# A change to a kernel

A Trainium2 kernel in raw Bass for eight cores. Each change is traced through the code before it is run; then its result is given, and at the end why.

## The inputs

From the reference program:

~~~python
kernel_name = 'mk_seq_preln_d1_jaxref_1024_f5beac'
def setup_inputs(seed: int = 0):
    np.random.seed(seed)
    _w = jnp.asarray
    def _L0_attn_setup():
        import jax, jax.numpy as jnp
        import numpy as np
        HEADS = 16
        key = jax.random.key(seed)
        k0, k1, k2, k3 = jax.random.split(key, 4)
        B, S, E, D = (4, 2048, 1024, 64)
        return {'x': jax.random.normal(k0, (B, S, E), dtype=jnp.float32), 'Wq': jax.random.normal(k1, (E, D), dtype=jnp.float32) * E ** (-0.5), 'Wk': jax.random.normal(k2, (E, D), dtype=jnp.float32) * E ** (-0.5), 'Wv': jax.random.normal(k3, (E, D), dtype=jnp.float32) * E ** (-0.5)}
    _L0_attn_in = _L0_attn_setup()
    def _L0_ffn_setup():
        import jax, jax.numpy as jnp
        import numpy as np
        DIM = 1024
        def _reference_tuple_inner(x, W_r, W_k, W_v, mu_r, mu_k):
            B, T, C = x.shape
            x_prev = jnp.concatenate([jnp.zeros((B, 1, C), x.dtype), x[:, :-1, :]], axis=1)
            xr = mu_r * x + (1.0 - mu_r) * x_prev
            xk = mu_k * x + (1.0 - mu_k) * x_prev
            r = jax.nn.sigmoid(jnp.einsum('btc,dc->btd', xr, W_r))
            k = jnp.einsum('btc,dc->btd', xk, W_k)
            k_act = jnp.square(jax.nn.relu(k))
            out = r * jnp.einsum('btc,dc->btd', k_act, W_v)
            new_state = x[:, -1, :]
            return (out, new_state)
        key = jax.random.key(seed)
        ks = jax.random.split(key, 6)
        B, T, C = (8, 2048, DIM)
        x = jax.random.normal(ks[0], (B, T, C), dtype=jnp.float32)
        s = 1.0 / np.sqrt(C)
        W_r = jax.random.uniform(ks[1], (C, C), jnp.float32, -s, s)
        W_k = jax.random.uniform(ks[2], (C, C), jnp.float32, -s, s)
        W_v = jax.random.uniform(ks[3], (C, C), jnp.float32, -s, s)
        mu_r = jax.random.uniform(ks[4], (C,), jnp.float32)
        mu_k = jax.random.uniform(ks[5], (C,), jnp.float32)
        return {'x': x, 'W_r': W_r, 'W_k': W_k, 'W_v': W_v, 'mu_r': mu_r, 'mu_k': mu_k}
    _L0_ffn_in = _L0_ffn_setup()
    _d = {
        "L0_attn_x": _L0_attn_in["x"],
        "L0_attn_Wq": _L0_attn_in["Wq"],
        "L0_attn_Wk": _L0_attn_in["Wk"],
        "L0_attn_Wv": _L0_attn_in["Wv"],
        "L0_ffn_W_r": _L0_ffn_in["W_r"],
        "L0_ffn_W_k": _L0_ffn_in["W_k"],
        "L0_ffn_W_v": _L0_ffn_in["W_v"],
        "L0_ffn_mu_r": _L0_ffn_in["mu_r"],
        "L0_ffn_mu_k": _L0_ffn_in["mu_k"],
    }
    _x0 = _d["L0_attn_x"]
    _d["L0_attn_x"] = jax.random.normal(jax.random.fold_in(jax.random.key(seed), 1), (4, 4096, 1024), dtype=_x0.dtype)
    del _x0
    return _d
~~~

## The kernel

This version passes the check below. Parts that the changes do not touch are left out, as marked.

~~~python
import numpy as np
from contextlib import ExitStack
import concourse.bass as bass
import concourse.mybir as mybir
from concourse.bass_utils import run_bass_kernel_spmd
F32 = mybir.dt.float32
BF16 = mybir.dt.bfloat16
AF = mybir.ActivationFunctionType
ALU = mybir.AluOpType
AX = mybir.AxisListType
S = 4096
C = 1024
D = 64
CT = 8
KT = 32
TT = 32
TOWN = 16
EPS = 1e-5
RC = 1.0 / C
NPT = 8
NF2 = 20
FBLK = [1, 2, 3, 0]
LN2SEQ = [3] + list(range(4, 16)) + [0, 1, 2]
_PROGRAM_CACHE = {}
def unit_order():
    groups = [[], [], [], [], [], [], [], []]
    for kt in range(4):
        for n in range(4):
            groups[n].append((kt, 512 * n, 512))
    for kt in range(4, 8):
        groups[1].append((kt, 0, 1024))
    for kt in range(8, 12):
        groups[2].append((kt, 0, 1024))
    for kt in range(4, 12):
        groups[3].append((kt, 1024, 1024))
    for kt in range(12, 16):
        for i0 in (0, 1024):
            groups[3].append((kt, i0, 1024))
    for kt in range(16, 20):
        for i0 in (0, 1024):
            groups[4].append((kt, i0, 1024))
    for kt in range(16):
        groups[5].append((kt, 2048, 1024))
    for kt in range(16):
        groups[7].append((kt, 3072, 1024))
    for kt in range(16, 20):
        for i0 in (2048, 3072):
            groups[7].append((kt, i0, 1024))
    for kt in range(20, 32):
        for i0 in (0, 1024, 2048, 3072):
            groups[7].append((kt, i0, 1024))
    return groups
def build_program():
    nc = bass.Bass("TRN2", target_bir_lowering=False)
    x_in = nc.dram_tensor("x_in", [S, C], F32, kind="ExternalInput").ap()
    wqk_in = nc.dram_tensor("wqk_in", [128, 8 * 128], F32, kind="ExternalInput").ap()
    wv_in = nc.dram_tensor("wv_in", [128, 8 * D], F32, kind="ExternalInput").ap()
    wr_in = nc.dram_tensor("wr_in", [128, 8 * C], F32, kind="ExternalInput").ap()
    wk_in = nc.dram_tensor("wk_in", [128, 8 * C], F32, kind="ExternalInput").ap()
    wv2_in = nc.dram_tensor("wv2_in", [128, 8 * C], F32, kind="ExternalInput").ap()
    mu_in = nc.dram_tensor("mu_in", [128, 16], F32, kind="ExternalInput").ap()
    xh_in = nc.dram_tensor("xh_in", [128, 8], F32, kind="ExternalInput").ap()
    hmask_in = nc.dram_tensor("hmask_in", [128, 1], F32, kind="ExternalInput").ap()
    idsw_in = nc.dram_tensor("idsw_in", [128, 256], F32, kind="ExternalInput").ap()
    y_out = nc.dram_tensor("y_out", [2048, C], F32, kind="ExternalOutput").ap()
    groups = unit_order()
    units = [u for g in groups for u in g]
    NU = len(units)
# ... lines 69 to 75 left out
    for n, g in enumerate(groups):
        for u in g:
# ... lines 78 to 87 left out
            ps_after.append(cnt)
    f_of = [u % 2 if u < NF2 else (u - NF2 + 2) % 3 for u in range(NU)]
    f_prev = [max([p for p in range(u) if f_of[p] == f_of[u]], default=-1) for u in range(NU)]
    ctx = ExitStack()
    e = ctx.enter_context
    with ctx:
        idsw = e(nc.sbuf_tensor("idsw", [128, 256], BF16))
        identf = e(nc.sbuf_tensor("identf", [128, 128], F32))
        mu = e(nc.sbuf_tensor("mu", [128, 16], F32))
        hmask = e(nc.sbuf_tensor("hmask", [128, 1], F32))
        xh = e(nc.sbuf_tensor("xh", [128, 8], F32))
        onesf = e(nc.sbuf_tensor("onesf", [128, 128], F32))
        mhalf = e(nc.sbuf_tensor("mhalf", [128, 2], F32))
        dumb = e(nc.sbuf_tensor("dumb", [128, 4], F32))
        bnst = e(nc.sbuf_tensor("bnst", [128, 4, 12], F32))
        ag = e(nc.sbuf_tensor("ag", [128, TT, 2], F32))
        nmean = e(nc.sbuf_tensor("nmean", [128, TT], F32))
        vpe = e(nc.sbuf_tensor("vpe", [128, TT], F32))
        rstd = e(nc.sbuf_tensor("rstd", [128, TT], F32))
        so = e(nc.sbuf_tensor("so", [128, TOWN], F32))
        sp = e(nc.sbuf_tensor("sp", [128, TOWN], F32))
        mo = e(nc.sbuf_tensor("mo", [128, TOWN], F32))
        mean2 = e(nc.sbuf_tensor("mean2", [128, TOWN], F32))
        nmean2 = e(nc.sbuf_tensor("nmean2", [128, TOWN], F32))
        sm2 = e(nc.sbuf_tensor("sm2", [128, TOWN], F32))
        var2 = e(nc.sbuf_tensor("var2", [128, TOWN], F32))
        vpe2 = e(nc.sbuf_tensor("vpe2", [128, TOWN], F32))
        rstd2 = e(nc.sbuf_tensor("rstd2", [128, TOWN], F32))
        nmr2 = e(nc.sbuf_tensor("nmr2", [128, TOWN], F32))
        negm = e(nc.sbuf_tensor("negm", [128, KT], F32))
        ellp = e(nc.sbuf_tensor("ellp", [128, KT * 8], F32))
        ell = e(nc.sbuf_tensor("ell", [128, KT], F32))
        rell = e(nc.sbuf_tensor("rell", [128, KT], F32))
        hx = e(nc.sbuf_tensor("hx", [128, 16], F32))
        hs = e(nc.sbuf_tensor("hs", [128, 8], F32))
        hz = e(nc.sbuf_tensor("hz", [128, 8], F32))
        junkL = e(nc.sbuf_tensor("junkL", [128, 3, 1024 + KT], BF16))
        vs = e(nc.sbuf_tensor("vs", [128, KT * D], BF16))
        def opens(cms):
            return [cm.__enter__() for cm in cms]
        def closes(cms):
            for cm in reversed(cms):
                cm.__exit__(None, None, None)
        wqk_cm = [nc.sbuf_tensor("wqk", [128, 8, 128], BF16),
                  nc.sbuf_tensor("wv", [128, 8, D], BF16)]
        wqk, wv = opens(wqk_cm)
        closes(wqk_cm)
        xf_cm = [nc.sbuf_tensor("xf", [128, TOWN, D], F32)]
        xf, = [e(cm) for cm in xf_cm]
        p0_cm = [nc.sbuf_tensor("P0", [128, 16, 2048], BF16)]
        P0, = opens(p0_cm)
        closes(p0_cm)
        x1_cm = [nc.sbuf_tensor("x1", [128, TOWN, C], F32)]
        x1, = [e(cm) for cm in x1_cm]
        r1a_cm = [nc.sbuf_tensor("xst", [128, 8, C], F32),
                  nc.sbuf_tensor("zst", [128, 8, C], BF16),
                  nc.sbuf_tensor("zT", [128, 2, 8, 1024], BF16)]
        xst, zst, zT = opens(r1a_cm)
        closes(r1a_cm)
        r1b_cm = [nc.sbuf_tensor("wr", [128, 8, C], BF16),
                  nc.sbuf_tensor("wk", [128, 8, C], BF16),
                  nc.sbuf_tensor("wv2", [128, 8, C], BF16),
                  nc.sbuf_tensor("z1T", [128, 8, 1040], BF16),
                  nc.sbuf_tensor("xr", [128, 8, 512], BF16),
                  nc.sbuf_tensor("z1", [128, 2, C], BF16),
                  nc.sbuf_tensor("z1k", [128, C], BF16),
                  nc.sbuf_tensor("fill1", [128, 448], F32)]
        wr, wk, wv2, z1T, xr, z1, z1k, _f1 = [e(cm) for cm in r1b_cm]
        r2a_cm = [nc.sbuf_tensor("qk1", [128, S], BF16),
                  nc.sbuf_tensor("qk2", [128, S], BF16),
                  nc.sbuf_tensor("Prot", [128, 4, 2048], BF16),
                  nc.sbuf_tensor("junk", [128, 3, 1024], BF16),
                  nc.sbuf_tensor("vT", [128, 2, 512], BF16),
                  nc.sbuf_tensor("v_sb", [128, 4, 2, 4, D], BF16)]
        qk1, qk2, Prot, junk, vT, v_sb = opens(r2a_cm)
        closes(r2a_cm)
        r2b_cm = [nc.sbuf_tensor("dxk", [128, 2, 8, 512], BF16),
                  nc.sbuf_tensor("rr", [128, 4, C], BF16),
                  nc.sbuf_tensor("ka", [128, 8, 512], BF16),
                  nc.sbuf_tensor("tmp", [128, C], F32),
                  nc.sbuf_tensor("out_tok", [128, TOWN, D], F32),
                  nc.sbuf_tensor("rl", [128, 2, 1024], BF16)]
        dxk, rr, ka, tmp, out_tok, rl = [e(cm) for cm in r2b_cm]
        outT = tmp
        w8 = tmp[:, 0:512].rearrange("p (a d) -> p a d", d=D)
        F = [e(nc.psum_tensor(f"F{i}", [128, 1024], F32)) for i in range(2)]
        tx_cm = [nc.psum_tensor(f"tx{i}", [128, 8, 128], BF16) for i in range(2)]
        tx = opens(tx_cm)
        closes(tx_cm)
        F.append(e(nc.psum_tensor("F2", [128, 1024], F32)))
        tb_cm = [nc.psum_tensor(f"tb{i}", [128, 8, 128], BF16) for i in range(2)]
        tb = opens(tb_cm)
        closes(tb_cm)
        tf_cm = [nc.psum_tensor(f"tf{i}", [128, 512], F32) for i in range(2)]
        tf = opens(tf_cm)
        closes(tf_cm)
        acc = e(nc.psum_tensor("acc", [128, 1024], F32))
        sem = lambda name: e(nc.semaphore(name))
        D_ID = sem("D_ID")
        D_WQK = sem("D_WQK")
        D_WV = sem("D_WV")
        D_C = sem("D_C")
        D_X = [sem(f"D_X{s}") for s in range(8)]
        D_ZT = [sem(f"D_ZT{s}") for s in range(8)]
        D_R = [sem(f"D_R{t}") for t in range(TOWN)]
        D_WR = sem("D_WR")
        D_WK = sem("D_WK")
        D_WV2 = sem("D_WV2")
        D_T2 = [sem(f"D_T2{i}") for i in range(2)]
        D_Y = sem("D_Y")
        V_C = sem("V_C")
        V_ST = sem("V_ST")
        G_ST = sem("G_ST")
        G_Z = sem("G_Z")
        P_T = sem("P_T")
        A_T = sem("A_T")
        P_QK = sem("P_QK")
        V_QK = sem("V_QK")
        P_SW = sem("P_SW")
        V_SW = sem("V_SW")
        P_V = sem("P_V")
        V_V = sem("V_V")
        P_VT = sem("P_VT")
        V_VT = sem("V_VT")
        P_MX = sem("P_MX")
        V_MX = sem("V_MX")
        P_S = sem("P_S")
        A_EXP = sem("A_EXP")
        V_VS = sem("V_VS")
        P_O = sem("P_O")
        A_OT = sem("A_OT")
        V_OT = sem("V_OT")
        P_OTT = sem("P_OTT")
        A_TOK = sem("A_TOK")
        V_XF = sem("V_XF")
        V_X1 = sem("V_X1")
        V_ST2 = sem("V_ST2")
        R_ST2 = sem("R_ST2")
        V_NM = sem("V_NM")
        A_SD = sem("A_SD")
        A_Z1 = sem("A_Z1")
        P_T2 = sem("P_T2")
        A_T2 = sem("A_T2")
        G_C0 = sem("G_C0")
        V_D = sem("V_D")
        V_XR = sem("V_XR")
        V_XK = sem("V_XK")
        P_R = sem("P_R")
        A_SIG = sem("A_SIG")
        P_K = sem("P_K")
        A_RL = sem("A_RL")
        A_KA = sem("A_KA")
        P_F = sem("P_F")
        V_TMP = sem("V_TMP")
        V_Y = sem("V_Y")
        P_H = sem("P_H")
        V_H = sem("V_H")
        G_H = sem("G_H")
        block = e(nc.Block())
        def own_p(kt):
            return P0[:, kt, :] if kt < 16 else Prot[:, kt % 4, :]
        def vkt(kt):
            return v_sb[:, kt // 8, (kt // 4) % 2, kt % 4, :]
        c_blk = lambda q: 16 + 512 * (FBLK[q] % 2)
        xr_n = lambda q, j: min(j + 1, 3) if q == 0 else 2 * q + 2 + j // 2
        LN2GRP = [(3, 8), (8, 16), (0, 3)]
        ln2_grp = lambda t_: 0 if 3 <= t_ < 8 else 1 if t_ >= 8 else 2
        x1_n = lambda q, j: 2 + 4 * q + j
        NP2 = 5
        t2_n = lambda s: 16 * ((s - NP2) // 2 + 1)
        @block.sync
        def _(sy):
            def load_x(i):
                if i >= 8:
                    sy.wait_ge(G_Z, i - 7)
                sy.dma_start(out=xst[:, i % 8, :],
                             in_=x_in[i * 128:(i + 1) * 128, :]).then_inc(D_X[i % 8], 16)
            for i in range(8):
                load_x(i)
            sy.dma_start(out=identf[:, :], in_=idsw_in[:, 0:128]).then_inc(D_C, 16)
            sy.dma_start(out=mu[:, :], in_=mu_in).then_inc(D_C, 16)
            sy.dma_start(out=hmask[:, :], in_=hmask_in).then_inc(D_C, 16)
            sy.dma_start(out=xh[:, :], in_=xh_in).then_inc(D_C, 16)
            for i in range(TT):
                if i >= NPT:
                    sc = i // 8
                    sy.wait_ge(G_Z, i + 1)
                    if i % 8 == 0 and sc >= 2:
                        sy.wait_ge(P_QK, 2 * (sc - 2) + 2)
                        sy.wait_ge(P_V, 2 * (sc - 2) + 2)
                    sy.dma_start_transpose(
                        out=zT[:, sc % 2, :, (i % 8) * 128:(i % 8 + 1) * 128],
                        in_=zst[:, i % 8, :]).then_inc(D_ZT[i % 8], 16)
                if i + 8 < TT:
                    load_x(i + 8)
            for t_ in range(TOWN):
                sy.wait_ge(P_O, 4 * (t_ + 1))
                sy.dma_start(out=x1[:, t_, :],
                             in_=x_in[t_ * 128:(t_ + 1) * 128, :]).then_inc(D_R[t_], 16)
            for q in range(4):
                if q < 3:
                    for j in range(4):
                        s = x1_n(q + 1, j) - 1
                        t_ = LN2SEQ[s] if s < 16 else 3
                        c0 = 16 + 128 * (t_ % 8)
                        if s < 16:
                            sy.wait_ge(A_Z1, s + 1)
                        else:
                            sy.wait_ge(D_T2[s % 2], t2_n(s - 2))
                        sy.wait_ge(V_XK, q)
                        sy.dma_start_transpose(
                            out=z1T[:, :, c0:c0 + 128],
                            in_=z1[:, s % 2, :] if s < 16 else z1k[:, :]
                            ).then_inc(D_T2[s % 2], 16)
                for j in range(4):
                    t_ = 4 * FBLK[q] + j
                    for h in range(2 if 4 * q + j == 15 else 1):
                        cs = slice(512 * h, 512 * h + 512) if 4 * q + j == 15 else slice(0, C)
                        sy.wait_ge(V_Y, 4 * q + j + 1 + h)
                        sy.dma_start(out=y_out[t_ * 128:(t_ + 1) * 128, cs],
                                     in_=x1[:, t_, cs]).then_inc(D_Y, 16)
            sy.wait_ge(D_Y, 16 * (TOWN + 1))
        @block.gpsimd
        def _(g):
            g.dma_start(out=idsw[:, :], in_=idsw_in).then_inc(D_ID, 16)
            g.wait_ge(D_X[1], 16)
            g.dma_start(out=wqk[:, :, :].rearrange("p a b -> p (a b)"),
                        in_=wqk_in).then_inc(D_WQK, 16)
            g.wait_ge(V_C, 2)
            def scale(a, w, n):
                g.wait_ge(V_ST, 3 * (a + w))
                g.tensor_scalar(nmean[:, a:a + w], ag[:, a:a + w, 0], -1.0, None,
                                ALU.mult).then_inc(G_ST, 1)
                g.tensor_scalar(vpe[:, a:a + w], ag[:, a:a + w, 1], EPS, None,
                                ALU.add).then_inc(G_ST, 1)
                g.wait_ge(G_ST, 3 * n + 2)
                g.tensor_tensor(rstd[:, a:a + w], vpe[:, a:a + w],
                                bass.AP(mhalf, 0, [[2, 128], [0, w]]),
                                ALU.pow).then_inc(G_ST, 1)
                g.wait_ge(G_ST, 3 * n + 3)
            def apply(i):
                if NPT <= i - 8:
                    g.wait_ge(D_ZT[i % 8], 16 * (i // 8 - 1))
                elif i >= 8:
                    g.wait_ge(P_T, i - 7)
                g.tensor_scalar(zst[:, i % 8, :], xst[:, i % 8, :],
                                nmean[:, i:i + 1], rstd[:, i:i + 1],
                                ALU.add, ALU.mult).then_inc(G_Z, 1)
            for h in range(4):
                scale(2 * h, 2, h)
                apply(2 * h)
                apply(2 * h + 1)
                if h == 1:
                    g.dma_start(out=wv[:, :, :].rearrange("p a b -> p (a b)"),
                                in_=wv_in).then_inc(D_WV, 16)
            for n in range(2, 8):
                scale(4 * n, 4, n + 2)
                for i in range(4 * n, 4 * n + 4):
                    apply(i)
            g.wait_ge(G_Z, TT)
            for i in range(TT - 8, TT):
                g.wait_ge(D_ZT[i % 8], 16 * (i // 8))
            g.dma_start(out=wr[:, :, :].rearrange("p a b -> p (a b)"),
                        in_=wr_in).then_inc(D_WR, 16)
            g.dma_start(out=wk[:, :, :].rearrange("p a b -> p (a b)"),
                        in_=wk_in).then_inc(D_WK, 16)
            g.dma_start(out=wv2[:, :, :].rearrange("p a b -> p (a b)"),
                        in_=wv2_in).then_inc(D_WV2, 16)
            for i in (1, 2):
                a, b = LN2GRP[i]
                g.wait_ge(V_ST2, 11 * i + 11)
                g.wait_ge(R_ST2, i)
                g.tensor_tensor(rstd2[:, a:b], vpe2[:, a:b],
                                bass.AP(mhalf, 0, [[2, 128], [0, b - a]]),
                                ALU.pow).then_inc(R_ST2, 1)
            g.wait_ge(A_T2, 5)
            g.wait_ge(V_XK, 1)
            g.tensor_copy(z1T[:, :, 15:16], z1T[:, :, 1039:1040]).then_inc(G_C0, 1)
            g.wait_ge(V_H, 7)
            g.tensor_tensor(hs[:, 4:5], hs[:, 3:4], mhalf[:, 0:1], ALU.pow).then_inc(G_H, 1)
        @block.vector
        def _(v):
            v.memset(mhalf[:, :], -0.5).then_inc(V_C, 1)
            v.memset(onesf[:, :], 1.0).then_inc(V_C, 1)
            v.memset(dumb[:, :], 0.0).then_inc(V_C, 1)
            def stats_a(i):
                v.wait_ge(D_X[i % 8], 16 * (i // 8 + 1))
                v.bn_stats(bnst[:, i % 4, 0:6], xst[:, i % 8, 0:512]).then_inc(V_ST, 1)
            def stats_b(i):
                v.bn_stats(bnst[:, i % 4, 6:12], xst[:, i % 8, 512:1024]).then_inc(V_ST, 1)
                v.wait_ge(V_ST, 3 * i + 2)
                v.bn_aggr(ag[:, i, :], bnst[:, i % 4, :]).then_inc(V_ST, 1)
            def stats(i):
                stats_a(i)
                stats_b(i)
            def qk_evac(n):
                v.wait_ge(P_QK, n + 1)
                v.tensor_copy(qk1[:, n * 512:(n + 1) * 512], tf[0][:, :]).then_inc(V_QK, 1)
            def sw_evac(n):
                v.wait_ge(P_SW, n + 1)
                v.tensor_copy(qk2[:, n * 512:(n + 1) * 512], tf[1][:, :]).then_inc(V_SW, 1)
            def v_evac(sc):
                v.wait_ge(P_V, 2 * sc + 2)
                v.tensor_copy(vT[:, sc % 2, :], tf[1][:, :]).then_inc(V_V, 1)
            def vt_evac(sc):
                v.wait_ge(P_VT, sc + 1)
                v.tensor_copy(v_sb[:, sc, :, :, :],
                              tb[1][:, 0:4, :].rearrange("p m (h d) -> p h m d", d=D)
                              ).then_inc(V_VT, 1)
            def mx(n):
                v.wait_ge(P_MX, n + 1)
                v.reduce_max(negm[:, 4 * n:4 * n + 4],
                             tf[0][:, :].rearrange("p (a b) -> p a b", b=128),
                             axis=AX.X, negate=True).then_inc(V_MX, 1)
            for i in range(9):
                stats(i)
            qk_evac(0)
            stats_a(9)
            sw_evac(0)
            stats_b(9)
            mx(0)
            for i in range(10, 14):
                stats(i)
            qk_evac(1)
            stats_a(14)
            sw_evac(1)
            mx(1)
            stats_b(14)
            stats(15)
            v_evac(0)
            vt_evac(0)
            qk_evac(2)
            stats_a(16)
            sw_evac(2)
            mx(2)
            stats_b(16)
            stats(17)
            qk_evac(3)
            stats_a(18)
            sw_evac(3)
            mx(3)
            stats_b(18)
            stats(19)
            stats(20)
            stats(21)
            v_evac(1)
            stats(22)
            vt_evac(1)
            stats(23)
            qk_evac(4)
            stats_a(24)
            sw_evac(4)
            mx(4)
            stats_b(24)
            stats(25)
            qk_evac(5)
            stats_a(26)
            sw_evac(5)
            mx(5)
            stats_b(26)
            stats(27)
            v_evac(2)
            stats(28)
            vt_evac(2)
            stats(29)
            stats(30)
            stats(31)
            qk_evac(6)
            sw_evac(6)
            mx(6)
            qk_evac(7)
            sw_evac(7)
            mx(7)
            v_evac(3)
            vt_evac(3)
            def x_fold(t_):
                v.wait_ge(D_R[t_], 16)
                v.reduce_sum(xf[:, t_, :], x1[:, t_, :].rearrange("p (j d) -> p d j", d=D),
                             axis=AX.X).then_inc(V_XF, 1)
            for kt in range(KT):
                v.wait_ge(A_EXP, last_unit[kt] + 1)
                v.reduce_sum(ell[:, kt:kt + 1], ellp[:, 8 * kt:8 * kt + pieces[kt]],
# ... lines 470 to 481 left out
            def ln2_x1(s):
                t_ = LN2SEQ[s]
                v.tensor_tensor(
                    x1[:, t_, :], x1[:, t_, :],
                    bass.AP(out_tok, t_ * D, [[TOWN * D, 128], [0, 16], [1, D]]),
                    ALU.add).then_inc(V_X1, 1)
# ... lines 488 to 521 left out
            def ln2_shift(i):
                a, b = LN2GRP[i]
                if i == 0:
                    v.wait_ge(A_SD, 1)
                    v.reciprocal(rstd2[:, a:b], vpe2[:, a:b]).then_inc(R_ST2, 1)
                v.wait_ge(R_ST2, i + 1)
                v.tensor_tensor(nmr2[:, a:b], nmean2[:, a:b], rstd2[:, a:b],
                                ALU.mult).then_inc(V_NM, 1)
            def mix_d(c0, w, o, q, n_d):
                v.tensor_tensor(dxk[:, q % 2, :, o:o + w], z1T[:, :, c0:c0 + w],
                                z1T[:, :, c0 - 1:c0 + w - 1], ALU.subtract).then_inc(V_D, 1)
                v.wait_ge(V_D, n_d)
            def mix_r(c0, w, o, q):
                for ct in range(CT):
                    ins = v.scalar_tensor_tensor(
                        xr[:, ct, o:o + w], dxk[:, q % 2, ct, o:o + w], mu[:, ct:ct + 1],
                        z1T[:, ct, c0 - 1:c0 + w - 1], ALU.mult, ALU.add)
                ins.then_inc(V_XR, 1)
            def mix_k(q):
                c0 = c_blk(q)
                v.wait_ge(V_XR, xr_n(q, 3))
                for ct in range(CT):
                    ins = v.scalar_tensor_tensor(
                        dxk[:, q % 2, ct, :], dxk[:, q % 2, ct, :], mu[:, 8 + ct:9 + ct],
                        z1T[:, ct, c0 - 1:c0 + 511], ALU.mult, ALU.add)
                ins.then_inc(V_XK, 1)
# ... lines 548 to 613 left out
                        mix_d(c0, 256, 256 * h, q + 1, 4 + 2 * q + h)
                        v.wait_ge(P_R, 4 * q + 2 * h + 2)
                        mix_r(c0, 256, 256 * h, q + 1)
                for j in range(4):
                    t_ = 4 * FBLK[q] + j
                    v.wait_ge(P_F, 4 * q + j + 1)
                    v.wait_ge(A_SIG, 4 * q + j + 1)
                    if q or j:
                        v.wait_ge(V_Y, 4 * q + j)
                    if 4 * q + j < 15:
                        v.tensor_tensor(tmp[:, :], F[(8 + j) % 3][:, :], rr[:, j, :],
                                        ALU.mult).then_inc(V_TMP, 1)
                        v.wait_ge(V_TMP, 4 * q + j + 1)
                        v.tensor_tensor(x1[:, t_, :], x1[:, t_, :], tmp[:, :],
                                        ALU.add).then_inc(V_Y, 1)
                    else:
                        for h in range(2):
                            cs = slice(512 * h, 512 * h + 512)
                            v.wait_ge(P_F, 16 + h)
                            v.tensor_tensor(tmp[:, cs], F[(8 + j) % 3][:, cs], rr[:, j, cs],
                                            ALU.mult).then_inc(V_TMP, 1)
                            v.wait_ge(V_TMP, 16 + h)
                            v.tensor_tensor(x1[:, t_, cs], x1[:, t_, cs], tmp[:, cs],
                                            ALU.add).then_inc(V_Y, 1)
                    if q == 0 and j == 0:
                        v.wait_ge(P_H, 2)
                        v.tensor_copy(hs[:, 7:8], tf[0][:, 0:1]).then_inc(V_H, 1)
                        v.wait_ge(V_H, 1)
                        v.tensor_scalar(hx[:, 0:8], xh[:, :], hs[:, 7:8], None,
                                        ALU.add).then_inc(V_H, 1)
                        v.wait_ge(V_H, 2)
                        v.tensor_tensor(hx[:, 8:16], hx[:, 0:8], hx[:, 0:8],
                                        ALU.mult).then_inc(V_H, 1)
        @block.tensor
        def _(t):
            ident = idsw[:, 0:128]
            swap = idsw[:, 128:256]
            def T(i):
                t.wait_ge(G_Z, i + 1)
                if i >= 2:
                    t.wait_ge(A_T, i - 1)
                for ct in range(CT):
                    ins = t.transpose(tx[i % 2][:, ct, :],
                                      zst[:, i % 8, ct * 128:(ct + 1) * 128], ident)
                ins.then_inc(P_T, 1)
            def QK(n):
                if n == 0:
                    t.wait_ge(D_WQK, 16)
                if n < 2:
                    t.wait_ge(A_T, 4 * n + 4)
                else:
                    for i in range(4 * n, 4 * n + 4):
                        t.wait_ge(D_ZT[i % 8], 16 * (i // 8))
                if n >= 1:
                    t.wait_ge(V_MX, n)
                for ct in range(CT):
                    ins = t.matmul(tf[0][:, :], wqk[:, ct, :],
                                   zT[:, (n // 2) % 2, ct, (n % 2) * 512:(n % 2 + 1) * 512],
                                   start=(ct == 0), stop=(ct == CT - 1),
                                   skip_group_check=True)
                ins.then_inc(P_QK, 1)
            def SW(n):
                t.wait_ge(V_QK, n + 1)
                if n % 2:
                    t.wait_ge(V_SW, n)
                elif n:
                    t.wait_ge(V_VT, n // 2)
                t.matmul(tf[1][:, :], swap, qk1[:, n * 512:(n + 1) * 512],
                         start=True, stop=True, skip_group_check=True).then_inc(P_SW, 1)
            def MX(n):
                h = slice(64, 128) if n else slice(0, 64)
                kk, qq = (qk1, qk2) if n else (qk2, qk1)
                if n == 0:
                    t.wait_ge(V_SW, 1)
                for a in range(4):
                    kt = 4 * n + a
                    ins = t.matmul(tf[0][:, a * 128:(a + 1) * 128],
                                   kk[h, kt * 128:(kt + 1) * 128], qq[h, 0:512:4],
                                   start=True, stop=True, skip_group_check=True,
                                   tile_position=(64 if n else 0, 0))
                ins.then_inc(P_MX, 1)
            def VP(sc):
                if sc == 0:
                    t.wait_ge(D_WV, 16)
                t.wait_ge(V_SW, 2 * sc + 2)
                for ct in range(CT):
                    for h in range(2):
                        ins = t.matmul(tf[1][64 * h:64 * h + 64, :], wv[:, ct, :],
                                       zT[:, sc % 2, ct, h * 512:(h + 1) * 512],
                                       start=(ct == 0), stop=(ct == CT - 1),
                                       skip_group_check=True, tile_position=(0, 64 * h))
                        if ct == CT - 1:
                            ins.then_inc(P_V, 1)
            def VT(sc):
                t.wait_ge(V_V, sc + 1)
                for m in range(4):
                    ins = t.transpose(tb[1][:, m, :],
                                      vT[:, sc % 2, m * 128:(m + 1) * 128], ident)
                ins.then_inc(P_VT, 1)
            def fill(u_):
                kt, i0, w = units[u_]
                if u_ in g_first:
                    t.wait_ge(V_SW, g_first[u_] + 1)
                if u_ == NF2:
                    t.wait_ge(A_T, NPT)
                if f_prev[u_] >= 0:
                    t.wait_ge(A_EXP, f_prev[u_] + 1)
                f = F[f_of[u_]]
                t.matmul(f[:, 0:512], qk2[0:64, kt * 128:(kt + 1) * 128],
                         qk1[0:64, i0:i0 + 512], start=True, stop=True,
                         skip_group_check=True, tile_position=(0, 0)).then_inc(P_S, 1)
                if w == 1024:
                    t.matmul(f[:, 512:1024], qk1[64:128, kt * 128:(kt + 1) * 128],
                             qk2[64:128, i0 + 512:i0 + 1024], start=True, stop=True,
                             skip_group_check=True, tile_position=(64, 0)).then_inc(P_S, 1)
            def out_mm(kt):
                t.wait_ge(V_VS, 3 * kt + 3)
                for w in (0, 2, 1, 3):
                    half = w // 2
                    t.matmul(acc[64 * half:64 * half + 64, (w % 2) * 512:(w % 2 + 1) * 512],
                             vs[:, kt * D:(kt + 1) * D],
                             own_p(kt)[:, w * 512:(w + 1) * 512],
                             start=(kt == 0), stop=(kt == KT - 1), skip_group_check=True,
                             tile_position=(0, 64 * half)).then_inc(P_O, 1)
            begun = 0
            def scores(n):
                nonlocal begun
                for _ in range(n):
                    fill(begun)
                    begun += 1
            t.wait_ge(D_ID, 16)
            T(0)
            T(1)
            T(2)
            T(3)
            QK(0)
            T(4)
            T(5)
            SW(0)
            T(6)
            MX(0)
            scores(1)
            T(7)
            scores(1)
            QK(1)
            scores(2)
            SW(1)
            MX(1)
            scores(1)
            VP(0)
            scores(2)
            VT(0)
            scores(3)
            QK(2)
            scores(2)
            SW(2)
            MX(2)
            scores(6)
            QK(3)
            scores(2)
            SW(3)
            MX(3)
            scores(1)
            VP(1)
            scores(3)
            VT(1)
            scores(7)
            QK(4)
            scores(3)
            SW(4)
            MX(4)
            scores(4)
            QK(5)
            scores(3)
            SW(5)
            MX(5)
            scores(1)
            VP(2)
            scores(3)
            VT(2)
            scores(8)
            QK(6)
            scores(3)
            SW(6)
            MX(6)
            scores(3)
            QK(7)
            scores(3)
            SW(7)
            MX(7)
            scores(1)
            VP(3)
            scores(2)
            VT(3)
            nxt = begun
            done = 0
            t.wait_ge(V_MX, 8)
            t.wait_ge(V_VT, 4)
            while nxt < NU:
                fill(nxt)
                if done < KT and last_unit[done] + 4 <= nxt:
                    out_mm(done)
                    done += 1
                nxt += 1
            for kt in range(done, KT):
                out_mm(kt)
            t.wait_ge(A_EXP, NU)
            t.wait_ge(D_C, 64)
            for j in range(8):
# ... lines 823 to 830 left out
            def T2(s):
                if s >= 2:
                    t.wait_ge(A_T2, s - 1)
                t.wait_ge(A_Z1, s + 1)
                for ct in range(CT):
                    src = (z1k[:, ct * 128:(ct + 1) * 128] if s == 0
                           else z1[:, s % 2, ct * 128:(ct + 1) * 128])
                    ins = t.transpose(tb[s % 2][:, ct, :], src, ident)
                ins.then_inc(P_T2, 1)
# ... lines 840 to 915 left out
                                           vs[:, kt * D:(kt + 1) * D],
                                           junkL[:, halo_unit[kt] % 3, 1054 - kt:1055 - kt],
                                           start=(kt == 0), stop=(kt == KT - 1),
                                           skip_group_check=True,
                                           tile_position=(0, 64 * h))
                            if kt == KT - 1:
                                ins.then_inc(P_H, 1)
                V(q, 1)
                V(q, 2)
                V(q, 3)
                if q == 0:
                    t.wait_ge(V_C, 2)
                    t.wait_ge(V_H, 3)
                    t.matmul(tf[1][:, 0:16], onesf[:, :], hx[:, :], start=True, stop=True,
                             skip_group_check=True).then_inc(P_H, 1)
        @block.scalar
        def _(sc):
            sc.wait_ge(V_C, 3)
            sc.activation(dumb[:, 1:2], dumb[:, 0:1], AF.Exp)
            def t_evac(i):
                sc.wait_ge(P_T, i + 1)
                sc.activation(zT[:, i // 8, :, (i % 8) * 128:(i % 8 + 1) * 128],
                              tx[i % 2][:, :, :], AF.Copy).then_inc(A_T, 1)
            def exps(u_):
                kt, i0, w = units[u_]
                if u_ in g_first:
                    sc.wait_ge(V_MX, g_first[u_] + 1)
                if i0 == 0 and kt >= 20:
                    sc.wait_ge(P_O, 4 * (kt - 3))
                if i0 < 2048:
                    dst = own_p(kt)[:, i0:i0 + w]
                elif i0 == 2048:
                    dst = junk[:, u_ % 3, :]
                else:
                    dst = junkL[:, u_ % 3, 31 - kt:31 - kt + 1024]
                sc.wait_ge(P_S, ps_after[u_])
                sc.activation(dst, F[f_of[u_]][:, 0:w], AF.Exp, bias=negm[:, kt:kt + 1],
                              accum_out=ellp[:, ell_col[u_]:ell_col[u_] + 1]
                              ).then_inc(A_EXP, 1)
            for i in range(NPT):
                t_evac(i)
            for u_ in range(NU):
                exps(u_)
            sc.wait_ge(P_O, 4 * KT)
            sc.activation(outT[:, 0:512], acc[:, 0:512], AF.Copy).then_inc(A_OT, 1)
            sc.activation(dumb[:, 2:3], dumb[:, 0:1], AF.Sqrt)
            for h in range(2):
                sc.wait_ge(P_OTT, h + 1)
                sc.activation(
                    out_tok[:, :, :].rearrange("p (h j) d -> p h j d",
                                               h=2)[:, :, 4 * h:4 * h + 4, :],
                    F[0][:, 512 * h:512 * h + 512].rearrange("p (j h d) -> p h j d", h=2, d=D),
                    AF.Copy).then_inc(A_TOK, 1)
            def ln2_apply(s):
                t_ = LN2SEQ[s]
                sc.wait_ge(V_X1, s + 1)
                sc.wait_ge(V_NM, ln2_grp(t_) + 1)
                if 3 <= s < NP2 + 2:
                    sc.wait_ge(P_T2, s - 1)
                elif s >= NP2 + 2:
                    sc.wait_ge(D_T2[s % 2], t2_n(s - 2))
                sc.activation(z1k[:, :] if s == 0 else z1[:, s % 2, :], x1[:, t_, :],
                              AF.Identity,
                              bias=nmr2[:, t_:t_ + 1],
                              scale=rstd2[:, t_:t_ + 1]).then_inc(A_Z1, 1)
            def t2_evac(s):
                c0 = 16 + 128 * (LN2SEQ[s] % 8)
                sc.wait_ge(P_T2, s + 1)
                if s == 0:
                    sc.activation(z1T[:, :, 527:528], tb[0][:, :, 127:128],
                                  AF.Copy).then_inc(A_T2, 1)
                else:
                    sc.activation(z1T[:, :, c0:c0 + 128], tb[s % 2][:, :, :],
                                  AF.Copy).then_inc(A_T2, 1)
            def sig(q, j):
                sc.wait_ge(P_R, 4 * q + j + 1)
                if q >= 1:
                    sc.wait_ge(V_TMP, 4 * (q - 1) + j + 1)
                f = F[j % 3] if j < 3 else F[1]
                sc.activation(rr[:, j, :], f[:, :], AF.Sigmoid).then_inc(A_SIG, 1)
            def relu_sq(q, k_):
                sc.wait_ge(P_K, 4 * q + k_ + 1)
                sc.activation(rl[:, k_ % 2, :], F[k_ % 3][:, :], AF.Relu).then_inc(A_RL, 1)
                if q >= 1 and k_ == 0:
                    sc.wait_ge(P_F, 4 * q)
                sc.wait_ge(A_RL, 4 * q + k_ + 1)
                sc.activation(ka[:, 2 * k_:2 * k_ + 2, :].rearrange("p a b -> p (a b)"),
                              rl[:, k_ % 2, :], AF.Square).then_inc(A_KA, 1)
# ... lines 1004 to 1049 left out
    def rows(w):
        n = w.shape[1]
        return np.ascontiguousarray(w.reshape(8, 128, n).transpose(1, 0, 2).reshape(128, 8 * n))
# ... lines 1053 to 1084 left out
~~~

## The check

Each version is built for the chip and then run in the instruction-level simulator with its race detector on. The run must end, and the outputs must be finite and agree with the reference within bounds. A version can fail by a data race, a semaphore race, a deadlock, NaN or inf, wrong values, a read of memory that it has not written, or a refusal by the build. The simulator fills memory that was never written with NaN and refuses most reads of bytes that still belong to an earlier tile.

## Change 1, to the kernel above

~~~diff
--- before.py
+++ after.py
@@ -17,7 +17,8 @@
 TOWN = 16
 EPS = 1e-5
 RC = 1.0 / C
-NPT = 8
+NPT = 16
+NA = 8
 NF2 = 20
 FBLK = [1, 2, 3, 0]
 LN2SEQ = [3] + list(range(4, 16)) + [0, 1, 2]
@@ -201,6 +202,7 @@
         G_Z = sem("G_Z")
         P_T = sem("P_T")
         A_T = sem("A_T")
+        V_T = sem("V_T")
         P_QK = sem("P_QK")
         V_QK = sem("V_QK")
         P_SW = sem("P_SW")
@@ -246,6 +248,7 @@
         block = e(nc.Block())
         def own_p(kt):
             return P0[:, kt, :] if kt < 16 else Prot[:, kt % 4, :]
+        zt_n = lambda i: 16 * ((i - NPT) // 8 + 1)
         def vkt(kt):
             return v_sb[:, kt // 8, (kt // 4) % 2, kt % 4, :]
         c_blk = lambda q: 16 + 512 * (FBLK[q] % 2)
@@ -327,26 +330,26 @@
                 g.wait_ge(G_ST, 3 * n + 3)
             def apply(i):
                 if NPT <= i - 8:
-                    g.wait_ge(D_ZT[i % 8], 16 * (i // 8 - 1))
+                    g.wait_ge(D_ZT[i % 8], zt_n(i - 8))
                 elif i >= 8:
                     g.wait_ge(P_T, i - 7)
                 g.tensor_scalar(zst[:, i % 8, :], xst[:, i % 8, :],
                                 nmean[:, i:i + 1], rstd[:, i:i + 1],
                                 ALU.add, ALU.mult).then_inc(G_Z, 1)
-            for h in range(4):
+            for h in range(8):
                 scale(2 * h, 2, h)
                 apply(2 * h)
                 apply(2 * h + 1)
                 if h == 1:
                     g.dma_start(out=wv[:, :, :].rearrange("p a b -> p (a b)"),
                                 in_=wv_in).then_inc(D_WV, 16)
-            for n in range(2, 8):
-                scale(4 * n, 4, n + 2)
+            for n in range(4, 8):
+                scale(4 * n, 4, n + 4)
                 for i in range(4 * n, 4 * n + 4):
                     apply(i)
             g.wait_ge(G_Z, TT)
             for i in range(TT - 8, TT):
-                g.wait_ge(D_ZT[i % 8], 16 * (i // 8))
+                g.wait_ge(D_ZT[i % 8], zt_n(i))
             g.dma_start(out=wr[:, :, :].rearrange("p a b -> p (a b)"),
                         in_=wr_in).then_inc(D_WR, 16)
             g.dma_start(out=wk[:, :, :].rearrange("p a b -> p (a b)"),
@@ -380,6 +383,10 @@
             def stats(i):
                 stats_a(i)
                 stats_b(i)
+            def t_evac(i):
+                v.wait_ge(P_T, i + 1)
+                v.tensor_copy(zT[:, i // 8, :, (i % 8) * 128:(i % 8 + 1) * 128],
+                              tx[i % 2][:, :, :]).then_inc(V_T, 1)
             def qk_evac(n):
                 v.wait_ge(P_QK, n + 1)
                 v.tensor_copy(qk1[:, n * 512:(n + 1) * 512], tf[0][:, :]).then_inc(V_QK, 1)
@@ -406,28 +413,38 @@
             sw_evac(0)
             stats_b(9)
             mx(0)
-            for i in range(10, 14):
-                stats(i)
+            stats(10)
+            stats(11)
+            stats(12)
+            t_evac(8)
+            stats(13)
             qk_evac(1)
-            stats_a(14)
+            t_evac(9)
+            t_evac(10)
             sw_evac(1)
             mx(1)
-            stats_b(14)
+            t_evac(11)
+            stats(14)
+            v_evac(0)
             stats(15)
-            v_evac(0)
-            vt_evac(0)
             qk_evac(2)
             stats_a(16)
+            vt_evac(0)
+            mx(2)
             sw_evac(2)
-            mx(2)
             stats_b(16)
-            stats(17)
+            t_evac(12)
+            stats_a(17)
+            t_evac(13)
+            stats_b(17)
+            t_evac(14)
+            t_evac(15)
+            stats(18)
             qk_evac(3)
-            stats_a(18)
+            stats_a(19)
             sw_evac(3)
             mx(3)
-            stats_b(18)
-            stats(19)
+            stats_b(19)
             stats(20)
             stats(21)
             v_evac(1)
@@ -650,7 +667,9 @@
             swap = idsw[:, 128:256]
             def T(i):
                 t.wait_ge(G_Z, i + 1)
-                if i >= 2:
+                if i - 2 >= NA:
+                    t.wait_ge(V_T, i - 1 - NA)
+                elif i >= 2:
                     t.wait_ge(A_T, i - 1)
                 for ct in range(CT):
                     ins = t.transpose(tx[i % 2][:, ct, :],
@@ -661,9 +680,11 @@
                     t.wait_ge(D_WQK, 16)
                 if n < 2:
                     t.wait_ge(A_T, 4 * n + 4)
+                elif n < 4:
+                    t.wait_ge(V_T, 4 * n + 4 - NA)
                 else:
                     for i in range(4 * n, 4 * n + 4):
-                        t.wait_ge(D_ZT[i % 8], 16 * (i // 8))
+                        t.wait_ge(D_ZT[i % 8], zt_n(i))
                 if n >= 1:
                     t.wait_ge(V_MX, n)
                 for ct in range(CT):
@@ -715,7 +736,7 @@
                 if u_ in g_first:
                     t.wait_ge(V_SW, g_first[u_] + 1)
                 if u_ == NF2:
-                    t.wait_ge(A_T, NPT)
+                    t.wait_ge(V_T, NPT - NA)
                 if f_prev[u_] >= 0:
                     t.wait_ge(A_EXP, f_prev[u_] + 1)
                 f = F[f_of[u_]]
@@ -754,30 +775,41 @@
             MX(0)
             scores(1)
             T(7)
+            scores(2)
+            T(8)
+            QK(1)
             scores(1)
-            QK(1)
-            scores(2)
+            T(9)
+            T(10)
             SW(1)
             MX(1)
+            T(11)
             scores(1)
             VP(0)
+            QK(2)
+            scores(1)
+            VT(0)
+            scores(1)
+            MX(2)
+            SW(2)
             scores(2)
-            VT(0)
-            scores(3)
-            QK(2)
+            T(12)
+            scores(1)
+            T(13)
+            scores(1)
+            T(14)
+            scores(1)
+            T(15)
             scores(2)
-            SW(2)
-            MX(2)
-            scores(6)
             QK(3)
             scores(2)
             SW(3)
             MX(3)
-            scores(1)
+            scores(2)
             VP(1)
             scores(3)
             VT(1)
-            scores(7)
+            scores(8)
             QK(4)
             scores(3)
             SW(4)
@@ -952,9 +984,11 @@
                 sc.activation(dst, F[f_of[u_]][:, 0:w], AF.Exp, bias=negm[:, kt:kt + 1],
                               accum_out=ellp[:, ell_col[u_]:ell_col[u_] + 1]
                               ).then_inc(A_EXP, 1)
-            for i in range(NPT):
+            for i in range(NA - 1):
                 t_evac(i)
-            for u_ in range(NU):
+            exps(0)
+            t_evac(NA - 1)
+            for u_ in range(1, NU):
                 exps(u_)
             sc.wait_ge(P_O, 4 * KT)
             sc.activation(outT[:, 0:512], acc[:, 0:512], AF.Copy).then_inc(A_OT, 1)
~~~

### Trace

**Step 1. The hunks in order.**
- `NPT` goes from 8 to 16, and `NA = 8` is new.
- Semaphore `V_T` is new. `zt_n(i)` is new and counts `D_ZT`.
- GpSimd: `apply` and the tail use `zt_n`. There are eight pair scales, then four scales of width 4 with `n + 4`. They touch `nmean`, `vpe`, `rstd`, `zst`, `G_ST`.
- Vector: a new `t_evac` copies `tx[i % 2]` to `zT[:, 1]`. The sequence is reordered, with `mx(2)` now before `sw_evac(2)`.
- Tensor: `T`, `QK` and `fill` at `NF2` wait on `V_T`. T(8) to T(15) are added, QK(2) moves before VT(0), and MX(2) moves before SW(2).
- Scalar: seven `t_evac`, `exps(0)`, the eighth `t_evac`, then the rest.

**Step 2. GpSimd counts.** Do the `G_ST` waits still match? Pairs h = 0..7 leave 24. The first wide scale has n = 4 and passes 8: it waits for 3·8 + 2 = 26, which its own two increments reach, then 27. The last passes 11 and ends at 36. The `V_ST` wait for h = 7 is 48, which is stats(15). Counts agree.

**Step 3. `D_ZT`.** The sync queue transposes only i ≥ 16. `zt_n(16)` = 16, `zt_n(23)` = 16, `zt_n(24)` = 32 and `zt_n(31)` = 32, so each slot gets two DMAs. `apply(24)` waits `D_ZT[0]` ≥ 16, which is the transpose of tile 16. `apply(23)` takes the other branch and waits P_T ≥ 16, which is T(15), the reader of slot 7. QK(4) waits 16 on slots 0 to 3. For sc = 2 the sync queue waits P_QK ≥ 2 and P_V ≥ 2 before overwriting `zT[:, 0]`; for sc = 3, 4 and 4. Those cover the readers of each half.

**Step 4. `tx` handover.** The `tx` tensors sit in the banks that F2 takes later. T(8) waits A_T ≥ 7, so `tx[0]` was read by scalar t_evac(6). T(9) has i − 2 = 7, below NA, so it waits A_T ≥ 8. T(10) waits V_T ≥ 1, which is t_evac(8). T(15) waits V_T ≥ 6, which is t_evac(13). Unit 20 is the first on F2, since (0 + 2) % 3 = 2, and it waits V_T ≥ 8, the full count. Tensor has issued 18 units before VP(1), so unit 20 follows T(15). The F2 alias is guarded. The new copy reads bf16 PSUM and writes bf16 SBUF on VectorE, which is legal.

**Step 5. Unit groups.** Group sizes are 4, 8, 8, 20 and so on. Unit 4 comes after T(11), hence after SW(1). Unit 12 comes after T(15), hence after SW(2). Unit 20 follows SW(3). At QK(4) 29 units are issued, and unit 40 is still after SW(4). `g_first` itself is filled in left-out lines; its use here fits those positions.

**Step 6. Can the new order deadlock?**
- Scalar: exps(0) needs V_MX ≥ 1 and P_S. mx(0) needs MX(0), which precedes unit 0. t_evac(7) then meets T(7), issued right after unit 0. Unit 2 needs A_EXP ≥ 1, available.
- T(8) needs G_Z ≥ 9, hence stats(8) and stats(9), both before mx(0).
- Vector t_evac(8) meets T(8). T(10) needs G_Z ≥ 11, hence stats(11), which precedes t_evac(8).
- SW(1) needs qk_evac(1), which precedes t_evac(9). t_evac(9) and t_evac(10) come before sw_evac(1), matching T(9), T(10), SW(1).
- QK(2) needs V_T ≥ 4, which is t_evac(11), after mx(1). v_evac(0) comes later and VP(0) is earlier on tensor.
- T(14) needs stats(15), done well before. T(14) also waits V_T ≥ 5, which is t_evac(12).

No cycle is found through QK(3).

**Step 7. `stats` order.** Tiles still go 13, 14, 15, 16a, 16b, 17a, 17b, 18, 19a, 19b, so `v.wait_ge(V_ST, 3 * i + 2)` keeps its count.

**Step 8. Bank of `tf[1]` and `tb[1]`.** These alias. VP(0) waits V_SW ≥ 2, VT(0) waits V_V ≥ 1, and SW(2) waits V_VT ≥ 1 as n is even. Each writer waits for the last reader.

**Step 9. MX(2) ahead of SW(2).** What orders MX(2) behind qk_evac(2)? MX(2) runs `t.matmul(tf[0][:, a * 128:(a + 1) * 128], kk[h, kt * 128:(kt + 1) * 128], qq[h, 0:512:4], ...)` with n = 2, so kk = qk1, kt = 8..11, columns 1024..1535. Those columns are written by `v.tensor_copy(qk1[:, n * 512:(n + 1) * 512], tf[0][:, :]).then_inc(V_QK, 1)` at n = 2, giving V_QK = 3. MX waits only under `if n == 0`. Before the change the order came from SW(2)'s `t.wait_ge(V_QK, n + 1)`, and that wait now stands after MX(2).

Could another tensor wait stand in? The waits between QK(2) and MX(2) are these:
- Unit 5 waits for A_EXP ≥ 4.
- VT(0) waits for V_V ≥ 1. On vector, v_evac(0) comes before stats(15) and qk_evac(2), so it says nothing of the latter.
- Unit 6 waits for f_prev = 4, A_EXP ≥ 5. exps(4) needs V_MX ≥ 2, again earlier than qk_evac(2).

QK(2)'s own waits are V_T ≥ 4 and V_MX ≥ 2, both earlier too. None implies V_QK ≥ 3.

**Step 10. What that leaves.** MX(2) may read qk1 columns 1024..1535 while or before qk_evac(2) writes them. It also overwrites `tf[0]`, from which qk_evac(2) is still to read QK(2)'s result. That is a tensor write and a vector read on one PSUM bank with nothing ordering them, which the Trainium skill's PSUM page describes as a collision. stats(15), two bn_stats and an aggregate, stands on vector between v_evac(0) and qk_evac(2), so tensor has time to reach MX(2) first.

**Step 11. The others.** MX(1) and MX(3) still follow SW(1) and SW(3). SW(2) itself writes `tf[1]` after V_VT ≥ 1 and is fine. mx(2) waits P_MX ≥ 3 and so ends, even with bad data.

**Step 12. Weighing.** The handover of `tx` and `zT` closes, and no hang is found. The missing V_QK ≥ 3 before MX(2) holds on every schedule as an absent order, over both SBUF `qk1` and PSUM `tf[0]`. Wrong scores maxima or values could follow, but the race detector should meet the unordered accesses first. A data race is the forecast.

Verdict before the run: it fails with a data race (chance of passing: 4 in 100).

### Result

The version read memory that it had not written, or went out of bounds.

~~~text
RuntimeError: Attempt to read data for sbuf tensor qk1 (id: 54) accessed memory that's uninitialized
~~~

## Trying a fix

Step 9 found this fault. The message's uninitialized `qk1` is consistent with MX(2) reading columns 1024 to 1535 ahead of qk_evac(2). V_QK ≥ 3 is needed; a wait inside MX orders both `qk1` and `tf[0]` while keeping MX(2) ahead of SW(2).

~~~diff
--- before.py
+++ after.py
@@ -707,4 +707,6 @@
                 if n == 0:
                     t.wait_ge(V_SW, 1)
+                else:
+                    t.wait_ge(V_QK, n + 1)
                 for a in range(4):
                     kt = 4 * n + a
~~~

V_QK rises only when the copy completes, so MX(2) finds its columns written and `tf[0]` read out. On vector, qk_evac(2) needs only QK(2) and earlier work, so the wait adds no cycle. For other n above 0 the preceding SW(n) already waits for the same count. A second fault could still hide in the handover of `tx`, `zT` or `D_ZT`, but their printed counts close; left-out lines remain a small risk. Chance of passing: 91 in 100.

The patched version passed the check.

The run confirms that `t.wait_ge(V_QK, n + 1)` in `MX` lets this schedule pass; the patched version was not run on a chip. The patch cures the fault and keeps `MX(2)` ahead of `SW(2)`. It gives up any start of `MX(2)` before `qk_evac(2)` ends. At n = 1 and 3 to 7 the preceding `SW(n)` already waits for that count. The `qk1` and `tf[0]` orders were not tested apart.

## Why change 1 failed

The rule comes from the code: a reader on another engine needs a wait that implies the write, and a writer needs one that implies the last read. In the passing kernel `SW(2)` came first, and its own wait covered `MX(2)`.

A chip could be harmed too: maxima in `negm` taken from stale `qk1`, lost QK results in `tf[0]`, and possibly the collision error of the Trainium skill's PSUM page (not run).

The trace in hindsight. Steps 9 and 10 reached the missing order; step 12 chose the wrong symptom with "the race detector should meet the unordered accesses first". That was assumed. In the printed code only `qk_evac(2)` writes `qk1` columns 1024 to 1535 before `MX(2)` needs them, so an early read finds no data of this kernel at all. Step 10 had already noted that "tensor has time to reach MX(2) first", and the check counts a read of unwritten memory as a failure. Joined, these point to an unwritten read.

The `tf[0]` conflict of step 10 was not what the run reported. The same wait closes it in the patched version, since V_QK ≥ 3 follows the read by `qk_evac(2)`.

To carry over. When a queue's blocks are reordered, check whether a moved block relied on a wait inside the block it now precedes. If the unguarded read targets bytes with no earlier writer and its queue can arrive first, an unwritten read is the likelier report, though a race is not ruled out.
